# Interleaving dependent vector-engine work with the accumulation steps in the GAT edge pass and the weighted-sum edge pass

A Trainium2 kernel in raw Bass, reviewed for correctness before it was run.

## The reference

~~~python
import numpy as np
import jax
import jax.numpy as jnp
def _softmax(x, axis=-1):
    return jax.nn.softmax(x, axis=axis)
def _gelu(x):
    return jax.nn.gelu(x, approximate=True)
def _silu(x):
    return jax.nn.silu(x)
def _sigmoid(x):
    return jax.nn.sigmoid(x)
def _layernorm(x, axis=-1, eps=1e-05):
    m = jnp.mean(x, axis=axis, keepdims=True)
    v = jnp.var(x, axis=axis, keepdims=True)
    return (x - m) / jnp.sqrt(v + eps)
def _scatter_add(tgt, idx, src, axis=0):
    return tgt.at[idx].add(src)
def _segment_sum(src, seg, n):
    return jax.ops.segment_sum(src, seg, n)
kernel_name = 'mk_gnn_preln_d4_gnn_r8_354eee'
def setup_inputs(seed: int=0):
    np.random.seed(seed)
    _w = jnp.asarray
    def _rec_inputs():
        import jax
        import jax.numpy as jnp
        _gk = jax.random.key(seed)
        x = -0.000202 + 1 * jax.random.normal(jax.random.fold_in(_gk, 1), (12500, 128), jnp.float32)
        src = jax.random.randint(jax.random.fold_in(_gk, 2), (200000,), 0, 12500, jnp.int32)
        dst = jax.random.randint(jax.random.fold_in(_gk, 3), (200000,), 0, 12500, jnp.int32)
        _o = jnp.argsort(dst, stable=True)
        src = src[_o]
        dst = dst[_o]
        edge_attr_128 = 5.93493e-05 + 1.00006 * jax.random.normal(jax.random.fold_in(_gk, 11), (200000, 128), jnp.float32)
        return (x, src, dst, edge_attr_128)
    x, src, dst, edge_attr_128 = _rec_inputs()
    def _L0_gnn_setup():
        import jax, jax.numpy as jnp
        import numpy as np
        BN_EPS = 1e-05
        def _bn(x, g, b):
            mu = jnp.mean(x, axis=0)
            var = jnp.mean(jnp.square(x - mu), axis=0)
            return g * (x - mu) * jax.lax.rsqrt(var + BN_EPS) + b
        key = jax.random.key(seed)
        ks = jax.random.split(key, 18)
        N, E, Cin, H, L, Cout = (6250, 75000, 128, 128, 3, 128)
        s_in = 1.0 / np.sqrt(Cin)
        s_h = 1.0 / np.sqrt(H)
        s_2h = 1.0 / np.sqrt(2 * H)
        return {'x': jax.random.normal(ks[0], (N, Cin), jnp.float32), 'edge_index': jax.random.randint(ks[1], (2, E), 0, N, jnp.int32), 'edge_attr': jax.random.normal(ks[2], (E, Cin), jnp.float32), 'W_atom': jax.random.normal(ks[3], (Cin, H), jnp.float32) * s_in, 'b_atom': jnp.zeros((H,), jnp.float32), 'W_bond': jax.random.normal(ks[4], (Cin, H), jnp.float32) * s_in, 'b_bond': jnp.zeros((H,), jnp.float32), 'eps': jnp.zeros((L,), jnp.float32), 'W1': jax.random.normal(ks[5], (L, H, 2 * H), jnp.float32) * s_h, 'b1': jnp.zeros((L, 2 * H), jnp.float32), 'g1': jnp.ones((L, 2 * H), jnp.float32), 'be1': jnp.zeros((L, 2 * H), jnp.float32), 'W2': jax.random.normal(ks[6], (L, 2 * H, H), jnp.float32) * s_2h, 'b2': jnp.zeros((L, H), jnp.float32), 'gn': jnp.ones((L, H), jnp.float32), 'bet': jnp.zeros((L, H), jnp.float32), 'W_out': jax.random.normal(ks[7], (H, Cout), jnp.float32) * s_h, 'b_out': jnp.zeros((Cout,), jnp.float32)}
    _L0_gnn_all = _L0_gnn_setup()
    _L0_gnn_in = {k: v for k, v in _L0_gnn_all.items() if k in ('W_atom', 'b_atom', 'W_bond', 'b_bond', 'eps', 'W1', 'b1', 'g1', 'be1', 'W2', 'b2', 'gn', 'bet', 'W_out', 'b_out')}
    del _L0_gnn_all
    def _L1_gnn_setup():
        import jax, jax.numpy as jnp
        import numpy as np
        N_NODES = 12500
        N_EDGES = 78125
        D_IN = 128
        D_OUT = 128
        key = jax.random.key(seed)
        k1, k2, k3, k4, k5 = jax.random.split(key, 5)
        scale = 1.0 / np.sqrt(D_IN)
        x = jax.random.normal(k1, (N_NODES, D_IN), dtype=jnp.float32)
        edge_index = jax.random.randint(k2, (2, N_EDGES), 0, N_NODES, dtype=jnp.int64)
        W_l = jax.random.normal(k3, (D_IN, D_OUT), dtype=jnp.float32) * scale
        b_l = jax.random.normal(k4, (D_OUT,), dtype=jnp.float32) * scale
        W_r = jax.random.normal(k5, (D_IN, D_OUT), dtype=jnp.float32) * scale
        return {'x': x, 'edge_index': edge_index, 'W_l': W_l, 'b_l': b_l, 'W_r': W_r}
    _L1_gnn_all = _L1_gnn_setup()
    _L1_gnn_in = {k: v for k, v in _L1_gnn_all.items() if k in ('W_l', 'b_l', 'W_r')}
    del _L1_gnn_all
    def _L2_gnn_setup():
        import jax, jax.numpy as jnp
        import numpy as np
        N = 12500
        E = 200000
        IN_DIM = 128
        HEADS = 4
        OUT_DIM = 32
        ALPHA = 0.2
        EPS = 1e-08
        key = jax.random.key(seed)
        k1, k2, k3, k4, k5, k6 = jax.random.split(key, 6)
        x = jax.random.normal(k1, (N, IN_DIM), dtype=jnp.float32)
        edge_index = jax.random.randint(k2, (2, E), 0, N, dtype=jnp.int64)
        W = jax.random.normal(k3, (IN_DIM, HEADS * OUT_DIM), dtype=jnp.float32) * (2.0 / IN_DIM) ** 0.5
        A_left = jax.random.normal(k4, (HEADS, OUT_DIM, 1), dtype=jnp.float32) * (2.0 / OUT_DIM) ** 0.5
        A_right = jax.random.normal(k5, (HEADS, OUT_DIM, 1), dtype=jnp.float32) * (2.0 / OUT_DIM) ** 0.5
        residual_projection = jax.random.normal(k6, (IN_DIM, HEADS * OUT_DIM), dtype=jnp.float32) * (2.0 / IN_DIM) ** 0.5
        return {'x': x, 'edge_index': edge_index, 'W': W, 'A_left': A_left, 'A_right': A_right, 'residual_projection': residual_projection}
    _L2_gnn_all = _L2_gnn_setup()
    _L2_gnn_in = {k: v for k, v in _L2_gnn_all.items() if k in ('W', 'A_left', 'A_right', 'residual_projection')}
    del _L2_gnn_all
    def _L3_gnn_setup():
        import jax, jax.numpy as jnp
        import numpy as np
        N_NODES = 6250
        C_IN = 128
        C_OUT = 128
        N_EDGES = 100000
        NEG_SLOPE_GAT = 0.2
        NEG_SLOPE_ACT = 0.01
        EPS = 1e-05
        def _gatv2_block(x, edge_index, W_l, W_r, att, bias, ln_w, ln_b):
            n = x.shape[0]
            loop = jnp.arange(n, dtype=edge_index.dtype)
            src = jnp.concatenate([edge_index[0], loop])
            dst = jnp.concatenate([edge_index[1], loop])
            x_l = x @ W_l
            x_r = x @ W_r
            m = x_l[src] + x_r[dst]
            logits = jax.nn.leaky_relu(m, NEG_SLOPE_GAT) @ att
            seg_max = jax.ops.segment_max(logits, dst, num_segments=n)
            expv = jnp.exp(logits - seg_max[dst])
            denom = jax.ops.segment_sum(expv, dst, num_segments=n)
            alpha = expv / denom[dst]
            out = jax.ops.segment_sum(alpha[:, None] * x_l[src], dst, num_segments=n) + bias
            out = jax.nn.leaky_relu(out, NEG_SLOPE_ACT)
            mu = out.mean()
            out = out - mu
            std = jnp.sqrt((out * out).mean())
            out = out / (std + EPS)
            return out * ln_w + ln_b
        key = jax.random.key(seed)
        ks = jax.random.split(key, 8)
        s_in = 1.0 / np.sqrt(C_IN)
        x = jax.random.normal(ks[0], (N_NODES, C_IN), dtype=jnp.float32)
        edge_index = jax.random.randint(ks[1], (2, N_EDGES), 0, N_NODES, dtype=jnp.int64)
        W_l = jax.random.uniform(ks[2], (C_IN, C_OUT), jnp.float32, -s_in, s_in)
        W_r = jax.random.uniform(ks[3], (C_IN, C_OUT), jnp.float32, -s_in, s_in)
        att = jax.random.uniform(ks[4], (C_OUT,), jnp.float32, -1.0 / np.sqrt(C_OUT), 1.0 / np.sqrt(C_OUT))
        bias = jnp.zeros((C_OUT,), jnp.float32)
        ln_w = jnp.ones((C_OUT,), jnp.float32)
        ln_b = jnp.zeros((C_OUT,), jnp.float32)
        return {'x': x, 'edge_index': edge_index, 'W_l': W_l, 'W_r': W_r, 'att': att, 'bias': bias, 'ln_w': ln_w, 'ln_b': ln_b}
    _L3_gnn_all = _L3_gnn_setup()
    _L3_gnn_in = {k: v for k, v in _L3_gnn_all.items() if k in ('W_l', 'W_r', 'att', 'bias', 'ln_w', 'ln_b')}
    del _L3_gnn_all
    return {'x': x, 'src': src, 'dst': dst, 'edge_attr_128': edge_attr_128, 'L0_gnn_W_atom': _L0_gnn_in['W_atom'], 'L0_gnn_b_atom': _L0_gnn_in['b_atom'], 'L0_gnn_W_bond': _L0_gnn_in['W_bond'], 'L0_gnn_b_bond': _L0_gnn_in['b_bond'], 'L0_gnn_eps': _L0_gnn_in['eps'], 'L0_gnn_W1': _L0_gnn_in['W1'], 'L0_gnn_b1': _L0_gnn_in['b1'], 'L0_gnn_g1': _L0_gnn_in['g1'], 'L0_gnn_be1': _L0_gnn_in['be1'], 'L0_gnn_W2': _L0_gnn_in['W2'], 'L0_gnn_b2': _L0_gnn_in['b2'], 'L0_gnn_gn': _L0_gnn_in['gn'], 'L0_gnn_bet': _L0_gnn_in['bet'], 'L0_gnn_W_out': _L0_gnn_in['W_out'], 'L0_gnn_b_out': _L0_gnn_in['b_out'], 'L1_gnn_W_l': _L1_gnn_in['W_l'], 'L1_gnn_b_l': _L1_gnn_in['b_l'], 'L1_gnn_W_r': _L1_gnn_in['W_r'], 'L2_gnn_W': _L2_gnn_in['W'], 'L2_gnn_A_left': _L2_gnn_in['A_left'], 'L2_gnn_A_right': _L2_gnn_in['A_right'], 'L2_gnn_residual_projection': _L2_gnn_in['residual_projection'], 'L3_gnn_W_l': _L3_gnn_in['W_l'], 'L3_gnn_W_r': _L3_gnn_in['W_r'], 'L3_gnn_att': _L3_gnn_in['att'], 'L3_gnn_bias': _L3_gnn_in['bias'], 'L3_gnn_ln_w': _L3_gnn_in['ln_w'], 'L3_gnn_ln_b': _L3_gnn_in['ln_b']}
def reference(x, src, dst, edge_attr_128, L0_gnn_W_atom, L0_gnn_b_atom, L0_gnn_W_bond, L0_gnn_b_bond, L0_gnn_eps, L0_gnn_W1, L0_gnn_b1, L0_gnn_g1, L0_gnn_be1, L0_gnn_W2, L0_gnn_b2, L0_gnn_gn, L0_gnn_bet, L0_gnn_W_out, L0_gnn_b_out, L1_gnn_W_l, L1_gnn_b_l, L1_gnn_W_r, L2_gnn_W, L2_gnn_A_left, L2_gnn_A_right, L2_gnn_residual_projection, L3_gnn_W_l, L3_gnn_W_r, L3_gnn_att, L3_gnn_bias, L3_gnn_ln_w, L3_gnn_ln_b):
    import jax
    import jax.numpy as jnp
    def _L0_gnn_ref(x, edge_index, edge_attr, W_atom, b_atom, W_bond, b_bond, eps, W1, b1, g1, be1, W2, b2, gn, bet, W_out, b_out):
        import jax, jax.numpy as jnp
        import numpy as np
        BN_EPS = 1e-05
        def _bn(x, g, b):
            mu = jnp.mean(x, axis=0)
            var = jnp.mean(jnp.square(x - mu), axis=0)
            return g * (x - mu) * jax.lax.rsqrt(var + BN_EPS) + b
        N = x.shape[0]
        L = eps.shape[0]
        src, dst = (edge_index[0], edge_index[1])
        h = x @ W_atom + b_atom
        ea = edge_attr @ W_bond + b_bond
        for i in range(L):
            msg = jax.nn.relu(h[src] + ea)
            agg = jax.ops.segment_sum(msg, dst, num_segments=N)
            z = (1.0 + eps[i]) * h + agg
            z = z @ W1[i] + b1[i]
            z = jax.nn.relu(_bn(z, g1[i], be1[i]))
            z = z @ W2[i] + b2[i]
            h = jax.nn.relu(_bn(z, gn[i], bet[i]))
        return h @ W_out + b_out
    def _L1_gnn_ref(x, edge_index, W_l, b_l, W_r):
        import jax, jax.numpy as jnp
        import numpy as np
        N_NODES = 12500
        N_EDGES = 78125
        D_IN = 128
        D_OUT = 128
        src = edge_index[0]
        dst = edge_index[1]
        n = x.shape[0]
        msgs = x[src]
        agg = jax.ops.segment_sum(msgs, dst, num_segments=n)
        deg = jax.ops.segment_sum(jnp.ones_like(dst, dtype=x.dtype), dst, num_segments=n)
        mean = agg / jnp.maximum(deg, 1.0)[:, None]
        return mean @ W_l + b_l + x @ W_r
    def _L2_gnn_ref(x, edge_index, W, A_left, A_right, residual_projection):
        import jax, jax.numpy as jnp
        import numpy as np
        N = 12500
        E = 200000
        IN_DIM = 128
        HEADS = 4
        OUT_DIM = 32
        ALPHA = 0.2
        EPS = 1e-08
        n = x.shape[0]
        H = jnp.matmul(x, W).reshape(n, HEADS, OUT_DIM).transpose(1, 0, 2)
        H_s = jnp.einsum('hnd,hd->hn', H, A_left[..., 0])
        H_t = jnp.einsum('hnd,hd->hn', H, A_right[..., 0])
        src = edge_index[0]
        tgt = edge_index[1]
        s = H_s[:, src] + H_t[:, tgt]
        s = jnp.where(s >= 0, s, ALPHA * s)
        s = jnp.exp(s - jnp.max(s))
        denom = jnp.zeros((HEADS, n), dtype=s.dtype).at[:, src].add(s)
        alpha = s / (denom[:, src] + EPS)
        H_sf = H[:, tgt]
        agg = jnp.zeros((HEADS, n, OUT_DIM), dtype=H.dtype).at[:, src].add(alpha[..., None] * H_sf)
        agg = agg + jnp.matmul(x, residual_projection).reshape(n, HEADS, OUT_DIM).transpose(1, 0, 2)
        res = agg.transpose(1, 0, 2).reshape(n, HEADS * OUT_DIM)
        return jax.nn.elu(res)
    def _L3_gnn_ref(x, edge_index, W_l, W_r, att, bias, ln_w, ln_b):
        import jax, jax.numpy as jnp
        import numpy as np
        N_NODES = 6250
        C_IN = 128
        C_OUT = 128
        N_EDGES = 100000
        NEG_SLOPE_GAT = 0.2
        NEG_SLOPE_ACT = 0.01
        EPS = 1e-05
        def _gatv2_block(x, edge_index, W_l, W_r, att, bias, ln_w, ln_b):
            n = x.shape[0]
            loop = jnp.arange(n, dtype=edge_index.dtype)
            src = jnp.concatenate([edge_index[0], loop])
            dst = jnp.concatenate([edge_index[1], loop])
            x_l = x @ W_l
            x_r = x @ W_r
            m = x_l[src] + x_r[dst]
            logits = jax.nn.leaky_relu(m, NEG_SLOPE_GAT) @ att
            seg_max = jax.ops.segment_max(logits, dst, num_segments=n)
            expv = jnp.exp(logits - seg_max[dst])
            denom = jax.ops.segment_sum(expv, dst, num_segments=n)
            alpha = expv / denom[dst]
            out = jax.ops.segment_sum(alpha[:, None] * x_l[src], dst, num_segments=n) + bias
            out = jax.nn.leaky_relu(out, NEG_SLOPE_ACT)
            mu = out.mean()
            out = out - mu
            std = jnp.sqrt((out * out).mean())
            out = out / (std + EPS)
            return out * ln_w + ln_b
        return _gatv2_block(x, edge_index, W_l, W_r, att, bias, ln_w, ln_b)
    edge_index = jnp.stack([src, dst])
    h = jnp.maximum(_layernorm(x, axis=-1), 0.0)
    x = x + _L0_gnn_ref(h, edge_index, edge_attr_128, L0_gnn_W_atom, L0_gnn_b_atom, L0_gnn_W_bond, L0_gnn_b_bond, L0_gnn_eps, L0_gnn_W1, L0_gnn_b1, L0_gnn_g1, L0_gnn_be1, L0_gnn_W2, L0_gnn_b2, L0_gnn_gn, L0_gnn_bet, L0_gnn_W_out, L0_gnn_b_out)
    h = jnp.maximum(_layernorm(x, axis=-1), 0.0)
    x = x + _L1_gnn_ref(h, edge_index, L1_gnn_W_l, L1_gnn_b_l, L1_gnn_W_r)
    h = jnp.maximum(_layernorm(x, axis=-1), 0.0)
    x = x + _L2_gnn_ref(h, edge_index, L2_gnn_W, L2_gnn_A_left, L2_gnn_A_right, L2_gnn_residual_projection)
    h = jnp.maximum(_layernorm(x, axis=-1), 0.0)
    x = x + _L3_gnn_ref(h, edge_index, L3_gnn_W_l, L3_gnn_W_r, L3_gnn_att, L3_gnn_bias, L3_gnn_ln_w, L3_gnn_ln_b)
    return x
_drawn_inputs = setup_inputs
def setup_inputs(seed=0):
    import zlib
    import numpy as np
    out = dict(_drawn_inputs(seed))
    spreads = {'L0_gnn_b_atom': (0.0, 0.293),
     'L0_gnn_b_bond': (0.0, 0.1),
     'L0_gnn_eps': (0.0, 0.8),
     'L0_gnn_b1': (0.0, 0.8),
     'L0_gnn_g1': (1.0, 0.2),
     'L0_gnn_be1': (0.0, 0.1),
     'L0_gnn_b2': (0.0, 0.8),
     'L0_gnn_gn': (1.0, 0.2),
     'L0_gnn_bet': (0.0, 0.1),
     'L0_gnn_b_out': (0.0, 0.1),
     'L3_gnn_bias': (0.0, 0.1),
     'L3_gnn_ln_w': (1.0, 0.2),
     'L3_gnn_ln_b': (0.0, 0.1)}
    factors = {'L3_gnn_W_r': 8.0, 'L3_gnn_att': 3.244}
    for name, (base, spread) in spreads.items():
        noise = np.random.default_rng([zlib.crc32(name.encode()), seed]).standard_normal(out[name].shape)
        drawn = base * np.exp(spread * noise) if base else spread * noise
        out[name] = jnp.asarray(drawn.astype(out[name].dtype))
    for name, factor in factors.items():
        out[name] = (out[name] * factor).astype(out[name].dtype)
    return out
~~~

## The kernel before

This version passed the check below.

Parts that the change does not touch are left out, as marked.

~~~python
from contextlib import ExitStack, contextmanager
import concourse.bass as bass
from concourse import mybir
P = 128
N, E, D = 12500, 200000, 128
BLOCKS = -(-N // P)
NP = BLOCKS * P
TILES = -(-E // P)
UNROLL = 16
ROUNDS = -(-(TILES + BLOCKS - 1) // UNROLL)
STEPS = ROUNDS * UNROLL
G = 4
JG = UNROLL // G
TW = STEPS + 2 * UNROLL
KT = STEPS // P
SORT_ROUNDS = -(-TILES // UNROLL)
TPAD = SORT_ROUNDS * UNROLL
PAD_SRC = NP
PAD_DST = 20000
LAST_ROWS = N - (BLOCKS - 1) * P
W = 132
NB = 7
NR = BLOCKS // NB
L = 3
HID = 256
HEADS = 4
HD = 32
BN_EPS = 1e-5
LN_EPS = 1e-5
REC = STEPS * P + (TPAD - TILES + 1) * P
RADIX = 256
LAST = None
SKIP = ()
ALU = mybir.AluOpType
ACT = mybir.ActivationFunctionType
F32 = mybir.dt.float32
I32 = mybir.dt.int32
AX = mybir.AxisListType.X
# ... lines 39 to 46 left out
SOFT = []
@contextmanager
def phase(nc, name, sems, soft=()):
    with ExitStack() as ctx:
        names = sems.split() + ["gate"]
        first = SOFT[-1].sem.num + 1
        handles = [nc.alloc_semaphore(f"{name}_{n}", num=first + i) for i, n in enumerate(names)]
        s = {**dict(zip(names, handles)), **dict(zip(dict(soft), SOFT))}
        def sb(n, shape, dt=F32):
            return ctx.enter_context(nc.sbuf_tensor(f"{name}_{n}", shape, dt))
        def ps(n, shape, dt=F32):
            return ctx.enter_context(nc.psum_tensor(f"{name}_{n}", shape, dt))
# ... lines 59 to 63 left out
        for h in handles:
            nc.release_semaphore(h)
# ... lines 66 to 72 left out
def wait_soft(eng, soft, value):
    eng.wait_ge(soft.sem, soft.base + value)
def along(ap, n):
    return ap.unsqueeze(2).to_broadcast([ap.shape[0], ap.shape[1], n])
def across(ap, k):
    return ap.unsqueeze(1).to_broadcast([ap.shape[0], k, ap.shape[1]])
def load_registers(eng, row, name, lo, hi):
# ... lines 80 to 83 left out
def constants(nc, k):
    with phase(nc, "const", "zeroed iota ones") as (block, s, sb, ps):
        blk = block()
        @blk.gpsimd
        def _(pool):
            nc.gpsimd.memset(k.ident[:, :], 0.0).then_inc(s["zeroed"], 1)
            nc.gpsimd.memset(k.ones[:, :], 1.0).then_inc(s["zeroed"], 1)
            nc.gpsimd.iota(k.iota_i[:, :], pattern=[[1, P]], base=0, channel_multiplier=0).then_inc(s["zeroed"], 1)
            nc.gpsimd.iota(k.step_i[:, :], pattern=[[P, KT]], base=0, channel_multiplier=1).then_inc(s["zeroed"], 1)
            pool.wait_ge(s["zeroed"], 4)
            nc.gpsimd.affine_select(out=k.ident[:, :], in_=k.ident[:, :], compare_op=ALU.not_equal, fill=1.0,
                                    base=0, pattern=[[-1, P]], channel_multiplier=1).then_inc(s["iota"], 1)
            nc.gpsimd.affine_select(out=k.not_before[:, :], in_=k.ones[:, :], compare_op=ALU.is_ge, fill=0.0,
                                    base=0, pattern=[[-1, P]], channel_multiplier=1).then_inc(s["iota"], 1)
            pool.wait_ge(s["iota"], 2)
        @blk.vector
        def _(dve):
            nc.vector.memset(k.zeros[:, :], 0.0).then_inc(s["ones"], 1)
            dve.wait_ge(s["zeroed"], 4)
            nc.vector.tensor_copy(k.iota[:, :], k.iota_i[:, :]).then_inc(s["ones"], 1)
            nc.vector.tensor_copy(k.step_f[:, :], k.step_i[:, :]).then_inc(s["ones"], 1)
            dve.wait_ge(s["ones"], 3)
def histogram(nc, k, name, cols_dram, tiled):
    with phase(nc, name, "keys cnt sums m rows row_in done scat_in") as (block, s, sb, ps):
# ... lines 108 to 143 left out
        def _(sp):
# ... lines 145 to 154 left out
            sp.dma_start(k.blockrow[:, 0:STEPS], k.blk_dram.rearrange("(a c) -> a c", a=1)).then_inc(s["done"], 16)
            sp.wait_ge(s["done"], 32 if tiled else 16)
        @blk.tensor
        def _(pe):
# ... lines 159 to 218 left out
def step_tables(nc, k, name, from_sort):
    with phase(nc, name, "stored split conv turned out tail kept",
# ... lines 221 to 261 left out
        def _(dve):
            for i in range(KT):
# ... lines 264 to 277 left out
                else:
                    nc.vector.tensor_scalar(val[:, i % n, 0:P], raw[:, i % n, 0:P], float(N - 1), None,
                                            ALU.min).then_inc(s["conv"], 1)
                    nc.vector.tensor_scalar(val[:, i % n, P:2 * P], raw[:, i % n, P:2 * P], k.locbase[:, i:i + 1],
                                            None, ALU.subtract).then_inc(s["conv"], 1)
            nc.vector.memset(k.idx[:, STEPS:TW], N if from_sort else 0).then_inc(s["tail"], 1)
            nc.vector.memset(k.loc[:, STEPS:TW], -1.0).then_inc(s["tail"], 1)
            nc.vector.memset(ends[:, :], -1).then_inc(s["tail"], 1)
            dve.wait_ge(s["tail"], 3)
# ... lines 287 to 295 left out
        def _(act):
            for i in range(KT):
                act.wait_ge(s["turned"], i + 1)
                nc.scalar.copy(k.idx[:, i * P:(i + 1) * P], turned[:, i % n, 0, :]).then_inc(s["out"], 1)
                nc.scalar.copy(k.loc[:, i * P:(i + 1) * P], turned[:, i % n, 1, :]).then_inc(s["out"], 1)
            act.wait_ge(s["out"], 2 * KT)
def places_by_source(nc, k):
    with phase(nc, "places", "keys ints blkf prefill filled prep base squared match counted picked added conv"
# ... lines 304 to 331 left out
        def _(dve):
# ... lines 333 to 337 left out
            nc.vector.tensor_scalar(before[:, :], k.not_before[:, :], -1.0, 1.0, ALU.mult, ALU.add).then_inc(s["prep"], 1)
            nc.vector.tensor_scalar(minus[:, :], k.iota[:, 0:BLOCKS + 1], -1.0, None, ALU.mult).then_inc(s["prep"], 1)
            nc.vector.memset(zero_row[:, :], 0.0).then_inc(s["prep"], 1)
            dve.wait_ge(s["keys"], 32)
# ... lines 342 to 401 left out
SCATTER_HIST, SCATTER_MLP = 11, 17
SCATTER_LAST = SORT_ROUNDS - SCATTER_HIST - 2 * SCATTER_MLP - 3 * NR
HALF = UNROLL // 2
# ... lines 405 to 427 left out
def program(nc, t, out):
    def sb(name, shape, dt=F32):
        return nc.alloc_sbuf_tensor(name, shape, dt)
    k = Kept()
    first = min(nc.free_semaphores)
    SOFT[:] = [Soft(nc.alloc_semaphore(f"soft{i}", num=first + i)) for i in range(JG + 2)]
# ... lines 434 to 446 left out
    k.rec_dram = nc.dram_tensor("rec_dram", (REC, 1), I32).ap()
    k.blk_dram = nc.dram_tensor("blk_dram", (STEPS,), I32).ap()
    k.tile_dram = nc.dram_tensor("tile_dram", (STEPS,), I32).ap()
    k.key_dram = nc.dram_tensor("key_dram", (STEPS * P + 2,), I32).ap()
    k.line_dram = nc.dram_tensor("line_dram", (STEPS * P,), F32).ap()
    k.seg_dram = nc.dram_tensor("seg_dram", (STEPS * P,), F32).ap()
    k.table = nc.dram_tensor("table", (NP, D), F32).ap()
    k.table_gat = nc.dram_tensor("table_gat", (NP, W), F32).ap()
    k.x_dram = nc.dram_tensor("x_dram", (NP, D), F32).ap()
    k.res_dram = nc.dram_tensor("res_dram", (NP, D), F32).ap()
    k.rows_dram = nc.dram_tensor("rows_dram", (ROUNDS * JG + 1, P, G * P), F32).ap()
    k.tables_dram = [(nc.dram_tensor(f"idx_dram{n}", (P, TW), I32).ap(),
                      nc.dram_tensor(f"loc_dram{n}", (P, TW), F32).ap(),
                      nc.dram_tensor(f"row_dram{n}", (1, TW), I32).ap()) for n in range(2)]
# ... lines 461 to 496 left out
LN_VECTOR = 7
def layer_norm_std(nc, s, act, i, st):
    await_(act, s, s["var"], i + 1)
    nc.scalar.activation(st[:, 2, :], st[:, 1, :], ACT.Sqrt).then_inc(s["std"], 1)
def blocks(ap, stride=P, width=P, n=NB):
    return ap.rearrange("p (b w) -> p b w", w=stride)[:, :, 0:width]
def node_input(nc, k, t):
    with phase(nc, "nin", "w x_free var std hn turned copied prod v stored used scat_in",
# ... lines 505 to 514 left out
        PER = LN_VECTOR + 3
# ... lines 516 to 561 left out
        def _(pe):
# ... lines 563 to 565 left out
            with pe.Fori(0, NR) as i:
# ... lines 567 to 574 left out
                ins.then_inc(s["prod"], 1)
def acc_rows(k, i, width=D, first=0):
    return k.acc[:, ds(i * (NB * W), NB * W)].rearrange("p (b w) -> p b w", w=W)[:, :, first:first + width]
def flat(psum):
    return psum.rearrange("p a b -> p (a b)")
HALVES = ((0, 512), (512, NB * P - 512))
def batch_norm(nc, s, dve, stats, agg, scale, bias, gain, shift, n, first):
# ... lines 582 to 588 left out
    nc.vector.tensor_scalar(agg[:, 0:n, 2], agg[:, 0:n, 1], BN_EPS, None, ALU.add).then_inc(s["bn_var"], 1)
    dve.wait_ge(s["bn_std"], 1 if first == 0 else 2)
    then(nc.vector.reciprocal(agg[:, 0:n, 2], agg[:, 0:n, 3]))
    then(nc.vector.tensor_tensor(scale, agg[:, 0:n, 2], gain, ALU.mult))
# ... lines 593 to 596 left out
def mlp(nc, k, t, layer):
    last = layer == L - 1
    with phase(nc, f"mlp{layer}", "w staged turned copied mm1 ev1 bn bn_var bn_std bn_out act1 mm2 ev2 act2 rows done "
# ... lines 600 to 628 left out
        NW = 3 + 6 + 3 + 2
# ... lines 630 to 761 left out
        def _(dve):
# ... lines 763 to 796 left out
            PER = LN_VECTOR + 4 if last else 2
            if last:
                dve.wait_ge(s["w"], 16 * (NW + 4))
            with dve.Fori(0, NR) as i:
# ... lines 801 to 816 left out
                else:
                    then(nc.vector.tensor_scalar(acc_rows(k, i), p, eps[:, layer + 1:layer + 2], None, ALU.mult))
                    then(nc.vector.tensor_tensor(acc_rows(k, i), acc_rows(k, i), p, ALU.add))
                    await_(dve, s, s["used"], i + 1)
                    nc.vector.tensor_tensor(tab[:, :, :], p, across(rowv[:, 0, :], NB), ALU.add).then_inc(s["rows"], 1)
                    await_(dve, s, s["rows"], i + 2)
                dve.sem_inc(s["done"], 1)
# ... lines 824 to 827 left out
def ring_counts(lead):
    return {f"gat{q}": 64 * (ROUNDS + (1 if q < lead else 0)) for q in range(JG)}
def gather_ring(nc, s, pool, k, idxs, rows, table, lead, width):
    gat = [s["gat0"], s["gat1"], s["gat2"], s["gat3"]]
    def gather(g, q):
        await_(pool, s, s["idx_ready"], g + 1)
        for u in range(G):
            pool.indirect_dma_start(rows[:, q, u, 0:width], None, table,
                                    bass.IndirectOffsetOnAxis(ap=idxs[:, q, u:u + 1], axis=0)).then_inc(gat[q].sem, 16)
    for g in range(lead):
        gather(g, g)
# ... lines 839 to 841 left out
    for q in range(JG):
        wait_soft(pool, gat[q], 64 * (ROUNDS + (1 if q < lead else 0)))
def refill(nc, s, k, act, idxs, m, q):
    nc.scalar.copy(idxs[:, q, :], k.idx[:, ds(m * G, G)]).then_inc(s["idx_ready"], 1)
def edges_gine(nc, k, t, layer):
    with phase(nc, f"gine{layer}", "w ea0 ea1 ea2 ea3 idx_ready hot bond added relu seg accd",
# ... lines 848 to 907 left out
                nc.scalar.activation(msg[:, j % 2], msg[:, j % 2], ACT.Relu).then_inc(s["relu"], 1)
                refill(nc, s, k, act, idxs, g + JG, j % JG)
            for m in range(JG):
                refill(nc, s, k, act, idxs, m, m)
            relu(0, 0)
            with act.Fori(0, ROUNDS) as r:
                for j in range(JG):
                    relu(r * JG + j + 1, j + 1)
        @blk.vector
        def _(dve):
            def messages(r, g, j):
                d = j % 2
                await_(dve, s, s["seg"], g + 1)
                nc.vector.tensor_tensor(hot[:, d], across(k.iota[:, :], G), along(k.loc[:, ds(g * G, G)], P),
                                        ALU.is_equal).then_inc(s["hot"], 1)
                await_(dve, s, s["bond"], g + JG + 1)
                await_(dve, s, gat[j % JG], (r + j // JG) * 64 + 64)
                nc.vector.tensor_tensor(msg[:, d], rows[:, j % JG], bond[:, d].rearrange("p (u f) -> p u f", f=P),
                                        ALU.add).then_inc(s["added"], 1)
            dve.sem_inc(s["added"], 2)
            dve.sem_inc(s["accd"], 2 * G)
            messages(0, 0, 0)
            with dve.Fori(0, ROUNDS) as r:
                where, _ = load_registers(dve, k.blockrow[0:1, ds(r * UNROLL, UNROLL)], f"b_{layer}", 0, BLOCKS - 1)
                for j in range(JG):
                    g = r * JG + j
                    messages(r, g + 1, j + 1)
                    accumulate(nc, s, dve, k, seg[:, j % 2], g, where[j * G:(j + 1) * G], D,
                               [u * P for u in range(G)])
            dve.wait_ge(s["accd"], STEPS + 2 * G)
def accumulate(nc, s, dve, k, seg, g, where, width, at, credits=2):
    await_(dve, s, s["seg"], g + 1 + credits)
    for u in range(G):
        a = k.acc[:, ds(where[u] * W, width)]
        dve.wait_ge(s["accd"], g * G + u + 2 * G)
        nc.vector.tensor_tensor(a, a, seg[:, at[u]:at[u] + width], ALU.add).then_inc(s["accd"], 1)
def bank_at(width):
    return [(u // 2) * 512 + (u % 2) * 256 for u in range(G)]
def edges_mean(nc, k):
    with phase(nc, "mean", "idx_ready hot seg accd one", soft=ring_counts(1)) as (block, s, sb, ps):
        rows = sb("rows", [P, JG, G, W])
        idxs = sb("idxs", [P, JG, G], I32)
        hot = sb("hot", [P, 2, G, P])
        seg = ps("seg", [P, 2, 1024])
        gat = [s["gat0"], s["gat1"], s["gat2"], s["gat3"]]
        at = bank_at(P + 1)
        blk = block()
        @blk.gpsimd
        def _(pool):
            gather_ring(nc, s, pool, k, idxs, rows, k.table, 1, D)
        @blk.tensor
        def _(pe):
            pe.sem_inc(s["seg"], 2)
            pe.wait_ge(s["one"], 1)
            with pe.Fori(0, ROUNDS) as r:
                for j in range(JG):
                    g, d = r * JG + j, j % 2
                    await_(pe, s, gat[j], r * 64 + 64)
                    await_(pe, s, s["hot"], g + 1)
                    await_(pe, s, s["accd"], g * G + G)
                    for u in range(G):
                        ins = nc.tensor.matmul(seg[:, d, at[u]:at[u] + P + 1], hot[:, d, u, :],
                                               rows[:, j, u, 0:P + 1], start=True, stop=True)
                    ins.then_inc(s["seg"], 1)
        @blk.scalar
        def _(act):
            for m in range(JG):
# ... lines 975 to 981 left out
        def _(dve):
            def one_hot(g, j):
                await_(dve, s, s["seg"], g + 1)
                nc.vector.tensor_tensor(hot[:, j % 2], across(k.iota[:, :], G), along(k.loc[:, ds(g * G, G)], P),
                                        ALU.is_equal).then_inc(s["hot"], 1)
            nc.vector.memset(rows[:, :, :, P:P + 1], 1.0).then_inc(s["one"], 1)
            dve.sem_inc(s["accd"], 2 * G)
            one_hot(0, 0)
            with dve.Fori(0, ROUNDS) as r:
                where, _ = load_registers(dve, k.blockrow[0:1, ds(r * UNROLL, UNROLL)], "b_mean", 0, BLOCKS - 1)
                for j in range(JG):
                    g = r * JG + j
                    one_hot(g + 1, j + 1)
                    accumulate(nc, s, dve, k, seg[:, j % 2], g, where[j * G:(j + 1) * G], P + 1, at)
            dve.wait_ge(s["accd"], STEPS + 2 * G)
def node_mean(nc, k, t):
    with phase(nc, "nmean", "w wa var std hn turned copied prod v stored used done staged deg tab_in "
# ... lines 999 to 1019 left out
        PER = 3 + LN_VECTOR + 1
# ... lines 1021 to 1047 left out
        def _(dve):
# ... lines 1049 to 1059 left out
            with dve.Fori(0, NR) as i:
# ... lines 1061 to 1065 left out
                then(nc.vector.reciprocal(rdeg[:, :], rdeg[:, :]))
                nc.vector.tensor_tensor(h[:, :, :], acc_rows(k, i), along(rdeg[:, :], P), ALU.mult).then_inc(s["staged"], 1)
                await_(dve, s, s["x_in"], 16 * i + 16)
                await_(dve, s, s["prod"], 2 * i + 1)
# ... lines 1070 to 1077 left out
            dve.sem_inc(s["moved"], 1)
            nc.vector.tensor_reduce(top[:, :], ht[:, :, :].rearrange("p b h -> p h b"), AX, ALU.max).then_inc(s["top"], 1)
            dve.wait_ge(s["row"], 1)
            once(nc.vector.tensor_reduce(topr[:, 0:1], small[0:HEADS, 0:P], AX, ALU.max))
# ... lines 1082 to 1093 left out
        def _(act):
            act.sem_inc(s["used"], 1)
            with act.Fori(0, NR) as i:
# ... lines 1097 to 1106 left out
                nc.scalar.copy(k.hsn[:, ds(i * NB, NB), :][:, 0:6, 0:HEADS].rearrange("p (q r) h -> p q r h", r=3),
                               big[:, 0:2, 0:3 * (P + 8)].rearrange("p q (r c) -> p q r c", r=3)[:, :, :, W:W + HEADS])
                nc.scalar.copy(k.hsn[:, ds(i * NB + 6, 1), 0:HEADS], big[:, 2:3, W:W + HEADS]).then_inc(s["done"], 1)
                nc.scalar.copy(res[:, :, :], blocks(flat(prod[:, :, :])[:, 0:NB * P])).then_inc(s["done"], 1)
        @blk.tensor
        def _(pe):
# ... lines 1113 to 1137 left out
            pe.wait_ge(s["top"], 1)
            nc.tensor.transpose(small[0:HEADS, 0:P], top[:, :], k.ident[:, :]).then_inc(s["row"], 1)
            pe.wait_ge(s["top"], 2)
            nc.tensor.matmul(small[:, P:P + HEADS], k.ones[0:HEADS, :], diag[:, :], start=True, stop=True
                             ).then_inc(s["row"], 1)
def edges_gat(nc, k):
    with phase(nc, "gat", "idx_ready hot turned copied left sc score_step score exped scaled seg accd",
# ... lines 1145 to 1159 left out
        def _(pe):
            def turn(g, j):
# ... lines 1162 to 1165 left out
                ins.then_inc(s["turned"], 1)
            def left_scores(g, j, where):
                await_(pe, s, s["copied"], g + 3)
                await_(pe, s, s["score"], g + 1)
                for u in range(G):
                    ins = nc.tensor.matmul(left[:, j % 2, u * 8:(u + 1) * 8], hotT[:, j % 2, u, :],
                                           k.hsn[:, ds(where[u], 1), :].rearrange("p b h -> p (b h)"),
                                           start=True, stop=True)
                ins.then_inc(s["left"], 1)
            def segment_sums(g, j):
                d = j % 2
                await_(pe, s, s["scaled"], g + 1)
                await_(pe, s, s["accd"], g * G + G)
                for u in range(G):
                    ins = nc.tensor.matmul(seg[:, d, at[u]:at[u] + W], hot[:, j % 4, u, :], part[:, d, u, :],
                                           start=True, stop=True)
                ins.then_inc(s["seg"], 1)
            pe.sem_inc(s["seg"], 4)
            where, _ = load_registers(pe, k.blockrow[0:1, 0:2 * G], "pb0", 0, BLOCKS - 1)
            turn(0, 0)
            turn(1, 1)
            left_scores(0, 0, where[0:G])
            turn(2, 2)
            left_scores(1, 1, where[G:2 * G])
            segment_sums(0, 0)
            with pe.Fori(0, ROUNDS) as r:
                where, _ = load_registers(pe, k.blockrow[0:1, ds(r * UNROLL + 2 * G, UNROLL)], "pb", 0, BLOCKS - 1)
                for j in range(JG):
                    g = r * JG + j
                    turn(g + 3, j + 3)
                    left_scores(g + 2, j + 2, where[j * G:(j + 1) * G])
                    segment_sums(g + 1, j + 1)
        @blk.scalar
        def _(act):
            def copy_turned(g, j):
                d = j % 2
                await_(act, s, s["turned"], g + 1)
                await_(act, s, s["left"], g + 1)
                nc.scalar.copy(hotT[:, d], turned[:, d].rearrange("p (u e) -> p u e", e=P)).then_inc(s["copied"], 1)
            def weights_of(g, j):
                d = j % 2
                await_(act, s, s["sc"], g + 1)
                await_(act, s, s["seg"], g + 3)
                nc.scalar.activation(part[:, d, :, P:W], ex[:, d], ACT.Exp).then_inc(s["exped"], 1)
            def next_indices(g, j):
                await_(act, s, s["scaled"], g + 1)
                refill(nc, s, k, act, idxs, g + JG, j % JG)
            act.sem_inc(s["copied"], 2)
            act.sem_inc(s["left"], 2)
            for m in range(JG):
                refill(nc, s, k, act, idxs, m, m)
            for m in range(3):
                copy_turned(m, m)
            weights_of(0, 0)
            next_indices(0, 0)
            with act.Fori(0, ROUNDS) as r:
                for j in range(JG):
                    g = r * JG + j
                    copy_turned(g + 3, j + 3)
                    weights_of(g + 1, j + 1)
                    next_indices(g + 1, j + 1)
        @blk.vector
        def _(dve):
            def one_hot(g, j):
                await_(dve, s, s["seg"], g + 1)
                nc.vector.tensor_tensor(hot[:, j % 4], across(k.iota[:, :], G), along(k.loc[:, ds(g * G, G)], P),
                                        ALU.is_equal).then_inc(s["hot"], 1)
            def scores(r, g, j):
                d = j % 2
                lv = left[:, d, 0:G * 8].rearrange("p (u c) -> p u c", c=8)
                await_(dve, s, s["left"], g + 3)
                await_(dve, s, gat[j % JG], (r + j // JG) * 64 + 64)
                nc.vector.tensor_tensor(t0[:, d], rows[:, j % JG, :, P:W], lv[:, :, 0:HEADS], ALU.add
                                        ).then_inc(s["score_step"], 1)
                await_(dve, s, s["score_step"], 2 * g + 1)
                nc.vector.scalar_tensor_tensor(sc[:, d], t0[:, d], 0.2, t0[:, d], ALU.mult, ALU.max
                                               ).then_inc(s["score_step"], 1)
                await_(dve, s, s["score_step"], 2 * g + 2)
                nc.vector.tensor_tensor(ex[:, d], sc[:, d], lv[:, :, HEADS:8], ALU.subtract).then_inc(s["sc"], 1)
                await_(dve, s, s["score"], g + 2)
                nc.vector.tensor_tensor(k.smax[:, :], k.smax[:, :], sc[:, d].rearrange("p u h -> p (u h)"), ALU.max
                                        ).then_inc(s["score"], 1)
            def scale(g, j):
                await_(dve, s, s["exped"], g + 1)
                hv = rows[:, j % JG, :, 0:P].rearrange("p u (h c) -> p u h c", c=HD)
                ov = part[:, j % 2, :, 0:P].rearrange("p u (h c) -> p u h c", c=HD)
                wv = part[:, j % 2, :, P:W].unsqueeze(3).to_broadcast([P, G, HEADS, HD])
                nc.vector.tensor_tensor(ov, hv, wv, ALU.mult).then_inc(s["scaled"], 1)
            dve.sem_inc(s["score"], 2)
            dve.sem_inc(s["accd"], 2 * G)
            for m in range(3):
                one_hot(m, m)
            scores(0, 0, 0)
            scale(0, 0)
            with dve.Fori(0, ROUNDS) as r:
                where, _ = load_registers(dve, k.blockrow[0:1, ds(r * UNROLL, UNROLL)], "b_gat", 0, BLOCKS - 1)
                for j in range(JG):
                    g = r * JG + j
                    one_hot(g + 3, j + 3)
                    scores(r, g + 1, j + 1)
                    accumulate(nc, s, dve, k, seg[:, j % 2], g, where[j * G:(j + 1) * G], W, at, 4)
                    scale(g + 1, j + 1)
            dve.wait_ge(s["accd"], STEPS + 2 * G)
            dve.wait_ge(s["score"], ROUNDS * JG + 3)
def node_gat(nc, k, t):
    with phase(nc, "ngat", "w once row top var std hn turned copied prod v stored used done right_read low "
               "expd", soft={"x_in": 32 * NR}) as (block, s, sb, ps):
        x, c, sq, h, res = (sb(n, [P, NB, P]) for n in ("x", "c", "sq", "h", "res"))
        st = sb("st", [P, 4, NB])
        hT = sb("hT", [P, NB * P])
        tab = sb("tab", [P, NB, P])
        wl, wr, att = sb("wl", [P, P]), sb("wr", [P, P]), sb("att", [P, P])
        e1, den = sb("e1", [P, NB, HEADS]), sb("den", [P, NB, HEADS])
        top = sb("top", [P, 1])
        topr = sb("topr", [1, 1])
        topb = sb("topb", [P, 1])
        turned, prod = ps("turned", [P, 2, 512]), ps("prod", [P, 2, 512])
        right = ps("right", [P, 2, 512])
        small = ps("small", [P, 512])
        blk = block()
        PER = 7 + LN_VECTOR + 4
        @blk.sync
        def _(sp):
            sp.dma_start(wl[:, :], t["L3_gnn_W_l"]).then_inc(s["w"], 16)
            sp.dma_start(wr[:, :], t["L3_gnn_W_r"]).then_inc(s["w"], 16)
            sp.dma_start(att[:, :], row_vector(t["L3_gnn_att"])).then_inc(s["w"], 16)
            with sp.Fori(0, NR) as i:
                await_(sp, s, s["hn"], i + 1)
                sp.dma_start(rows_of(k.x_dram, i), x[:, :, :]).then_inc(s["stored"], 16)
                await_(sp, s, s["done"], 2 * i + 2)
                sp.dma_start(rows_of(k.table, i), tab[:, :, :]).then_inc(s["stored"], 16)
# ... lines 1297 to 1306 left out
        def _(dve):
# ... lines 1308 to 1312 left out
            dve.wait_ge(s["w"], 48)
            nc.vector.tensor_reduce(top[:, :], k.smax[:, :], AX, ALU.max).then_inc(s["top"], 1)
            dve.wait_ge(s["row"], 1)
            nc.vector.tensor_reduce(topr[:, :], small[0:1, 0:P], AX, ALU.max).then_inc(s["top"], 1)
            dve.wait_ge(s["row"], 2)
            once(nc.vector.tensor_copy(topb[:, :], small[:, P:P + 1]))
# ... lines 1319 to 1385 left out
def edges_logits(nc, k, t):
    with phase(nc, "logit", "w st0 st1 st2 st3 idx_ready hot turned copied mm moved leaky dots "
# ... lines 1388 to 1399 left out
        def _(sp):
            sp.dma_start(att[:, :], row_vector(t["L3_gnn_att"])).then_inc(s["w"], 16)
            def store(r, g, j):
                await_(sp, s, gat[j], r * 64 + 64)
                sp.dma_start(k.rows_dram[ds(g, 1), :, :].rearrange("a p f -> (a p) f"),
                             rows[:, j].rearrange("p u f -> p (u f)")).then_inc(sto[j], 16)
# ... lines 1406 to 1409 left out
            for j in range(JG):
                sp.wait_ge(sto[j], 16 * (ROUNDS + (1 if j == 0 else 0)))
        @blk.gpsimd
        def _(pool):
            gather_ring(nc, s, pool, k, idxs, rows, k.table, 1, D)
        @blk.tensor
        def _(pe):
            def turn(g, j):
# ... lines 1418 to 1421 left out
                ins.then_inc(s["turned"], 1)
            def sides(r, g, j, where):
                d = j % 2
                await_(pe, s, s["copied"], g + 3)
                await_(pe, s, s["d"], g + 1)
                await_(pe, s, gat[j % JG], (r + j // JG) * 64 + 64)
                for u in range(G):
                    o = mm[:, d, u * P:(u + 1) * P]
# ... lines 1430 to 1473 left out
        def _(dve):
            def one_hot(g, j):
                await_(dve, s, s["turned"], g + 1)
                nc.vector.tensor_tensor(hot[:, j % 4], across(k.iota[:, :], G), along(k.loc[:, ds(g * G, G)], P),
                                        ALU.is_equal).then_inc(s["hot"], 1)
            def logits(g, j):
                d = j % 2
                await_(dve, s, s["moved"], g + 1)
                nc.vector.scalar_tensor_tensor(lk[:, d], m[:, d], 0.2, m[:, d], ALU.mult, ALU.max).then_inc(s["leaky"], 1)
                await_(dve, s, s["leaky"], g + 3)
                nc.vector.tensor_tensor(lk[:, d], lk[:, d], across(att[:, :], G), ALU.mult).then_inc(s["dots"], 1)
                await_(dve, s, s["dots"], g + 1)
                nc.vector.tensor_reduce(lg[:, d], lk[:, d], AX, ALU.add).then_inc(s["sums"], 1)
# ... lines 1487 to 1499 left out
def segment_maxima(nc, k):
    with phase(nc, "segmax", "v turned moved line keys back seg got ret exped row carry neg") as (block, s, sb, ps):
# ... lines 1502 to 1579 left out
        def _(pe):
# ... lines 1581 to 1585 left out
            for n in range(2):
# ... lines 1587 to 1589 left out
                pe.wait_ge(s["carry"], 2 * n + 2)
                lo = 2 if n else 0
                nc.tensor.matmul(small2[:, 0:1], srow[:, lo:lo + P], k.ones[0:1, 0:1], start=True, stop=True
                                 ).then_inc(s["row"], 1)
# ... lines 1594 to 1599 left out
def edges_sum(nc, k):
    with phase(nc, "wsum", "in0 in1 in2 in3 hot cols scaled seg accd") as (block, s, sb, ps):
# ... lines 1602 to 1605 left out
        ins_ = [s["in0"], s["in1"], s["in2"], s["in3"]]
        at = bank_at(P + 2)
        blk = block()
        @blk.sync
# ... lines 1610 to 1612 left out
                sp.dma_start(rows[:, j % JG, :], k.rows_dram[ds(g, 1), :, :].rearrange("a p f -> (a p) f")
                             ).then_inc(ins_[j % JG], 16)
            load(0, 0)
            with sp.Fori(0, ROUNDS) as r:
                for j in range(JG):
                    load(r * JG + j + 1, j + 1)
        @blk.scalar
        def _(act):
            def scale(r, g, j):
                d = j % 2
                await_(act, s, ins_[j % JG], (r + j // JG) * 16 + 16)
                await_(act, s, s["seg"], g + 3)
                wv = k.we[:, ds(g * G, G), :]
                nc.scalar.copy(x[:, d, :, P:P + 2], wv).then_inc(s["cols"], 1)
                await_(act, s, s["cols"], g + 1)
                for u in range(G):
                    ins = nc.scalar.activation(x[:, d, u, 0:P], rows[:, j % JG, u * P:(u + 1) * P], ACT.Copy,
                                               scale=x[:, d, u, P:P + 1])
                ins.then_inc(s["scaled"], 1)
            act.sem_inc(s["scaled"], JG)
            scale(0, 0, 0)
            with act.Fori(0, ROUNDS) as r:
                for j in range(JG):
                    scale(r, r * JG + j + 1, j + 1)
        @blk.tensor
        def _(pe):
            pe.sem_inc(s["seg"], 4)
            with pe.Fori(0, ROUNDS) as r:
                for j in range(JG):
                    g, d = r * JG + j, j % 2
                    await_(pe, s, s["hot"], g + 1)
                    await_(pe, s, s["scaled"], g + JG + 1)
                    await_(pe, s, s["accd"], g * G + G)
                    for u in range(G):
                        ins = nc.tensor.matmul(seg[:, d, at[u]:at[u] + P + 2], hot[:, j % 4, u, :], x[:, d, u, 0:P + 2],
                                               start=True, stop=True)
                    ins.then_inc(s["seg"], 1)
        @blk.vector
        def _(dve):
            def one_hot(g, j):
                await_(dve, s, s["seg"], g + 1)
                nc.vector.tensor_tensor(hot[:, j % 4], across(k.iota[:, :], G), along(k.loc[:, ds(g * G, G)], P),
                                        ALU.is_equal).then_inc(s["hot"], 1)
            dve.sem_inc(s["accd"], 2 * G)
            for j in range(3):
                one_hot(j, j)
            with dve.Fori(0, ROUNDS) as r:
                where, _ = load_registers(dve, k.blockrow[0:1, ds(r * UNROLL, UNROLL)], "b_sum", 0, BLOCKS - 1)
                for j in range(JG):
                    g = r * JG + j
                    one_hot(g + 3, j + 3)
                    accumulate(nc, s, dve, k, seg[:, j % 2], g, where[j * G:(j + 1) * G], P + 2, at, 4)
            dve.wait_ge(s["accd"], STEPS + 2 * G)
def node_out(nc, k, t, out):
    with phase(nc, "nout", "w used v once tot row sqd sq_sum rooted stored dst_free done", soft={"x_in": 32 * NR}) as (block, s, sb, ps):
        xl, c = sb("xl", [P, NB, P]), sb("c", [P, NB, P])
        dst = sb("dst", [P, NB, P])
        col = sb("col", [P, 4, NB])
        bias, lnw, lnb = sb("bias", [P, P]), sb("lnw", [P, P]), sb("lnb", [P, P])
        real = sb("real", [P, 1])
        part = sb("part", [P, BLOCKS])
        tot = sb("tot", [P, 2])
        mu, std = sb("mu", [P, 1]), sb("std", [P, 3])
        small = ps("small", [P, 2, 512])
        blk = block()
        PER, PER2 = 12, 3
        accv = k.acc[:, :].rearrange("p (b w) -> p b w", w=W)[:, :, 0:P]
        @blk.sync
        def _(sp):
            sp.dma_start(bias[:, :], row_vector(t["L3_gnn_bias"])).then_inc(s["w"], 16)
            sp.dma_start(lnw[:, :], row_vector(t["L3_gnn_ln_w"])).then_inc(s["w"], 16)
            sp.dma_start(lnb[:, :], row_vector(t["L3_gnn_ln_b"])).then_inc(s["w"], 16)
            with sp.Fori(0, NR) as i:
                await_(sp, s, s["done"], i + 1)
                sp.dma_start(rows_of(out, i), dst[:, :, :]).then_inc(s["stored"], 16)
                await_(sp, s, s["stored"], 16 * i + 16)
                sp.sem_inc(s["dst_free"], 1)
        @blk.gpsimd
        def _(pool):
            pool.sem_inc(s["used"], 1)
            for n, src in enumerate((k.table, k.x_dram)):
                with pool.Fori(0, NR) as i:
# ... lines 1695 to 1697 left out
        def _(dve):
# ... lines 1699 to 1705 left out
            with dve.Fori(0, NR) as i:
                then = Chain(dve, s, s["v"], i, PER)
                deg = k.deg[:, ds(i * NB, NB)]
                one = lambda f: acc_rows(k, i, 1, f).rearrange("p b a -> p (b a)")
                then(nc.vector.tensor_scalar(col[:, 0, :], deg, 1.0, None, ALU.max))
                then(nc.vector.tensor_scalar(col[:, 1, :], deg, 0.0, None, ALU.is_equal))
                then(nc.vector.reciprocal(col[:, 0, :], col[:, 0, :]))
# ... lines 1713 to 1716 left out
                await_(dve, s, s["x_in"], 16 * i + 16)
                then(nc.vector.tensor_tensor(c[:, :, :], xl[:, :, :], along(col[:, 0, :], P), ALU.mult))
                dve.sem_inc(s["used"], 1)
                then(nc.vector.tensor_tensor(c[:, :, :], c[:, :, :], acc_rows(k, i), ALU.add))
# ... lines 1721 to 1777 left out
def layers(nc, k, t, out):
# ... lines 1779 to 1783 left out
    def sb(name, shape):
        return nc.alloc_sbuf_tensor(name, shape, F32)
# ... lines 1786 to 1800 left out
_SMALL = ["L0_gnn_W_atom", "L0_gnn_b_atom", "L0_gnn_W_bond", "L0_gnn_b_bond", "L0_gnn_eps", "L0_gnn_W1", "L0_gnn_b1",
# ... lines 1802 to 1805 left out
def kernel(**inputs):
# ... lines 1807 to 1821 left out
    t = {name: nc.dram_tensor("in_" + name, a.shape, mybir.dt.from_np(a.dtype), kind="ExternalInput").ap()
         for name, a in arrays.items()}
    out = nc.dram_tensor("out_0", (NP, D), F32, kind="ExternalOutput").ap()
# ... lines 1825 to 1828 left out
~~~

## The change

Each add in `accumulate` waits for the previous add through `accd`, so the vector engine idles between them. The change gives `accumulate` a `between` hook and fills those gaps with independent work. In `edges_gat` the last three of the four dependent score steps of the next group are spread between the adds. In `edges_sum` the one-hot rows are built one tile at a time with `tensor_scalar`, two groups ahead instead of three, and the tensor engine's wait on `hot` now counts tiles.

~~~diff
--- before.py
+++ after.py
@@ -934,14 +934,16 @@
                     messages(r, g + 1, j + 1)
                     accumulate(nc, s, dve, k, seg[:, j % 2], g, where[j * G:(j + 1) * G], D,
                                [u * P for u in range(G)])
             dve.wait_ge(s["accd"], STEPS + 2 * G)
-def accumulate(nc, s, dve, k, seg, g, where, width, at, credits=2):
+def accumulate(nc, s, dve, k, seg, g, where, width, at, credits=2, between=None):
     await_(dve, s, s["seg"], g + 1 + credits)
     for u in range(G):
         a = k.acc[:, ds(where[u] * W, width)]
         dve.wait_ge(s["accd"], g * G + u + 2 * G)
         nc.vector.tensor_tensor(a, a, seg[:, at[u]:at[u] + width], ALU.add).then_inc(s["accd"], 1)
+        if between:
+            between(u)
 def bank_at(width):
     return [(u // 2) * 512 + (u % 2) * 256 for u in range(G)]
 def edges_mean(nc, k):
     with phase(nc, "mean", "idx_ready hot seg accd one", soft=ring_counts(1)) as (block, s, sb, ps):
@@ -1229,23 +1231,27 @@
             def one_hot(g, j):
                 await_(dve, s, s["seg"], g + 1)
                 nc.vector.tensor_tensor(hot[:, j % 4], across(k.iota[:, :], G), along(k.loc[:, ds(g * G, G)], P),
                                         ALU.is_equal).then_inc(s["hot"], 1)
-            def scores(r, g, j):
+            def score_step(r, g, j, n):
                 d = j % 2
                 lv = left[:, d, 0:G * 8].rearrange("p (u c) -> p u c", c=8)
-                await_(dve, s, s["left"], g + 3)
-                await_(dve, s, gat[j % JG], (r + j // JG) * 64 + 64)
-                nc.vector.tensor_tensor(t0[:, d], rows[:, j % JG, :, P:W], lv[:, :, 0:HEADS], ALU.add
-                                        ).then_inc(s["score_step"], 1)
-                await_(dve, s, s["score_step"], 2 * g + 1)
-                nc.vector.scalar_tensor_tensor(sc[:, d], t0[:, d], 0.2, t0[:, d], ALU.mult, ALU.max
-                                               ).then_inc(s["score_step"], 1)
-                await_(dve, s, s["score_step"], 2 * g + 2)
-                nc.vector.tensor_tensor(ex[:, d], sc[:, d], lv[:, :, HEADS:8], ALU.subtract).then_inc(s["sc"], 1)
-                await_(dve, s, s["score"], g + 2)
-                nc.vector.tensor_tensor(k.smax[:, :], k.smax[:, :], sc[:, d].rearrange("p u h -> p (u h)"), ALU.max
-                                        ).then_inc(s["score"], 1)
+                if n == 0:
+                    await_(dve, s, s["left"], g + 3)
+                    await_(dve, s, gat[j % JG], (r + j // JG) * 64 + 64)
+                    nc.vector.tensor_tensor(t0[:, d], rows[:, j % JG, :, P:W], lv[:, :, 0:HEADS], ALU.add
+                                            ).then_inc(s["score_step"], 1)
+                elif n == 1:
+                    await_(dve, s, s["score_step"], 2 * g + 1)
+                    nc.vector.scalar_tensor_tensor(sc[:, d], t0[:, d], 0.2, t0[:, d], ALU.mult, ALU.max
+                                                   ).then_inc(s["score_step"], 1)
+                elif n == 2:
+                    await_(dve, s, s["score_step"], 2 * g + 2)
+                    nc.vector.tensor_tensor(ex[:, d], sc[:, d], lv[:, :, HEADS:8], ALU.subtract).then_inc(s["sc"], 1)
+                else:
+                    await_(dve, s, s["score"], g + 2)
+                    nc.vector.tensor_tensor(k.smax[:, :], k.smax[:, :], sc[:, d].rearrange("p u h -> p (u h)"),
+                                            ALU.max).then_inc(s["score"], 1)
             def scale(g, j):
                 await_(dve, s, s["exped"], g + 1)
                 hv = rows[:, j % JG, :, 0:P].rearrange("p u (h c) -> p u h c", c=HD)
                 ov = part[:, j % 2, :, 0:P].rearrange("p u (h c) -> p u h c", c=HD)
@@ -1254,17 +1260,21 @@
             dve.sem_inc(s["score"], 2)
             dve.sem_inc(s["accd"], 2 * G)
             for m in range(3):
                 one_hot(m, m)
-            scores(0, 0, 0)
+            for n in range(4):
+                score_step(0, 0, 0, n)
             scale(0, 0)
             with dve.Fori(0, ROUNDS) as r:
                 where, _ = load_registers(dve, k.blockrow[0:1, ds(r * UNROLL, UNROLL)], "b_gat", 0, BLOCKS - 1)
                 for j in range(JG):
                     g = r * JG + j
                     one_hot(g + 3, j + 3)
-                    scores(r, g + 1, j + 1)
-                    accumulate(nc, s, dve, k, seg[:, j % 2], g, where[j * G:(j + 1) * G], W, at, 4)
+                    score_step(r, g + 1, j + 1, 0)
+                    def next_scores(u):
+                        if u < 3:
+                            score_step(r, g + 1, j + 1, u + 1)
+                    accumulate(nc, s, dve, k, seg[:, j % 2], g, where[j * G:(j + 1) * G], W, at, 4, next_scores)
                     scale(g + 1, j + 1)
             dve.wait_ge(s["accd"], STEPS + 2 * G)
             dve.wait_ge(s["score"], ROUNDS * JG + 3)
 def node_gat(nc, k, t):
@@ -1639,30 +1649,32 @@
             pe.sem_inc(s["seg"], 4)
             with pe.Fori(0, ROUNDS) as r:
                 for j in range(JG):
                     g, d = r * JG + j, j % 2
-                    await_(pe, s, s["hot"], g + 1)
+                    await_(pe, s, s["hot"], G * g + G)
                     await_(pe, s, s["scaled"], g + JG + 1)
                     await_(pe, s, s["accd"], g * G + G)
                     for u in range(G):
                         ins = nc.tensor.matmul(seg[:, d, at[u]:at[u] + P + 2], hot[:, j % 4, u, :], x[:, d, u, 0:P + 2],
                                                start=True, stop=True)
                     ins.then_inc(s["seg"], 1)
         @blk.vector
         def _(dve):
-            def one_hot(g, j):
-                await_(dve, s, s["seg"], g + 1)
-                nc.vector.tensor_tensor(hot[:, j % 4], across(k.iota[:, :], G), along(k.loc[:, ds(g * G, G)], P),
+            def one_hot(g, j, u):
+                if u == 0:
+                    await_(dve, s, s["seg"], g + 1)
+                nc.vector.tensor_scalar(hot[:, j % 4, u, :], k.iota[:, :], k.loc[:, ds(g * G + u, 1)], None,
                                         ALU.is_equal).then_inc(s["hot"], 1)
             dve.sem_inc(s["accd"], 2 * G)
-            for j in range(3):
-                one_hot(j, j)
+            for j in range(2):
+                for u in range(G):
+                    one_hot(j, j, u)
             with dve.Fori(0, ROUNDS) as r:
                 where, _ = load_registers(dve, k.blockrow[0:1, ds(r * UNROLL, UNROLL)], "b_sum", 0, BLOCKS - 1)
                 for j in range(JG):
                     g = r * JG + j
-                    one_hot(g + 3, j + 3)
-                    accumulate(nc, s, dve, k, seg[:, j % 2], g, where[j * G:(j + 1) * G], P + 2, at, 4)
+                    accumulate(nc, s, dve, k, seg[:, j % 2], g, where[j * G:(j + 1) * G], P + 2, at, 4,
+                               lambda u: one_hot(g + 2, j + 2, u))
             dve.wait_ge(s["accd"], STEPS + 2 * G)
 def node_out(nc, k, t, out):
     with phase(nc, "nout", "w used v once tot row sqd sq_sum rooted stored dst_free done", soft={"x_in": 32 * NR}) as (block, s, sb, ps):
         xl, c = sb("xl", [P, NB, P]), sb("c", [P, NB, P])
~~~

## The check

The check is the build for the chip, then a run in the instruction-level simulator with its race detector on. The run must end, and the outputs must be finite and agree with the reference within bounds. The ways it can end:

A. it passes
B. a data race: two accesses to the same memory (SBUF, PSUM or DRAM) that nothing orders, a PSUM bank conflict among them
C. a semaphore race: a wait that different increments can meet, or an increment or clear that is not ordered with a wait and can change what the wait sees
D. deadlock or hang: instructions wait on each other for ever, whether the build finds the cycle, the simulator stops, or the run times out
E. NaN or inf turns up in an output or on the way
F. wrong values: finite, but they differ from the reference by more than the check allows
G. a read of memory that was never written or still holds another tile's data, or an access out of bounds
H. the build refuses the kernel: no space, an operand or instruction that the hardware rules do not allow, or a check of the builder such as low-precision accumulation
I. the chip stops the program with an error

## The review, before the run

**`edges_sum`, hot counts.** The prelude makes groups 0 and 1, which is 8 increments. Trip g adds four for group g+2, leaving 8+4(g+1). PE waits `await_(pe, s, s["hot"], G * g + G)`, that is 4g+4, so all four tiles of groups 0..g are done. Group g's tiles were issued in trip g-2 or the prelude, so `accumulate(g)`, which needs `seg` ≥ g+5, never depends on work behind it. A lead of two is enough. The top count is 1672, the same as `accd` already reaches.

**`edges_sum`, hot reuse.** Group g+2 overwrites the slot of group g-2. `seg` starts at 4, so `seg` ≥ g+3 means PE finished g-2. The guard is issued only at `u == 0`, which is enough because DVE runs in order. `accumulate` has by then also seen g+5. PE may be reading group g+1, a different slot of four.

**`edges_sum`, indices.** `ds(g * G + u, 1)` reaches STEPS+7, and `k.loc` has TW = STEPS+32 columns with a -1.0 tail. `k.iota` and `k.loc` are fp32 and the comparison is unchanged. Output and input are both [P, P].

**`edges_sum`, tail.** The last `one_hot` (u=3) now follows the last add, so `dve.wait_ge(s["accd"], STEPS + 2 * G)` no longer covers it, and no one waits for its `hot` increment. A clear or a reuse of SBUF after the phase could race with it. The passing version has the same pattern. In `edges_gat`, ACT ends on a `refill` whose `idx_ready` count is ROUNDS*JG+5, while a lead-1 ring waits for at most ROUNDS*JG+1. Nothing after that refill waits for it on ACT. The phase exit must therefore already handle a pending last instruction.

**`edges_gat`, score chain.** For group g+1:
- Step 0 waits for `left` ≥ g+4 and the gather.
- Step 1 waits for `score_step` ≥ 2g+3.
- Step 2 waits for 2g+4.
- Step 3 waits for `score` ≥ g+3, the previous `smax` update.

The hook runs after adds 0, 1 and 2, so all three remaining steps are issued exactly once. The order among the steps is the old one. The final `score` wait is ROUNDS*JG+3 = 2 + (ROUNDS*JG+1).

**`edges_gat`, deadlock.** `accumulate(g)` now precedes the end of scores(g+1), so `seg` ≥ g+5 must not need them. `segment_sums(g)` needs `scaled` ≥ g+1, from the previous trip. The `left_scores(g+1)` ahead of it needs `score` ≥ g+2, which is scores(g-1). Neither needs scores(g+1). `scale(g+1)` waits for `exped`, whose `sc` increment is issued earlier in the same trip. ACT's preceding `copy_turned(g+3)` needs `one_hot(g+3)`, issued at the top of the trip.

**`edges_gat`, buffers and banks.**
- `left[(g+1)%2]` is rewritten by `left_scores(g+3)`, which needs `score` ≥ g+4. That is step 3 of g+1, after both reads.
- `seg` uses the other half, and PE's `accd` wait, `g * G + G`, releases a half only after all four adds two groups back.
- `ex` is rewritten after `scale(g-1)` saw `exped`, so ACT's read is finished.
- `rows` slots are refilled only after `scaled`.

**Accumulator.** Every add still waits for `g * G + u + 2 * G`. The hook does not touch `accd` or `k.acc`.

**Python.** Both closures are called inside the iteration that makes them, so late binding of `g` and `j` is harmless. The positional arguments match the new signature. Other callers get `between=None`.

**Least trusted place.** `k.loc[:, ds(g * G + u, 1)]` is a pointer scalar at a register-held offset. The visible old code uses dynamic offsets only for tensor operands. A builder refusal would come from here, as would trouble with registers for the extra offsets. The Trainium skill's VectorE page allows [P, 1] per-partition scalars but does not speak of a register-held address.

Chances: A 79, B 4, C 4, D 3, E 1, F 2, G 1, H 5, I 1.

Forecast: A

## The result

The version passed the check.

## Which parts matter

Each of these was run through the same check:

- the change without its part at lines 1652 to 1664 (from `def one_hot(g, j):`) of the kernel before: deadlocked ("DeadlockException: Deadlock detected! / simulate(): machine quiescent with 5 timeline(s) still parked — deadlock: /   core 0 I-10065: parked on SemWait { wait: SyncWait { sync_type: semaphore, id: 113, ant_name: Some("wsum_seg"), wait_mode: sem_ge_reg, wait_value: None, wait_reg: Some("Activation_tmp_10062") }, receive_overhead_ns: 4 }")

## Why

The pass rests mainly on two counts that had to change together in `edges_sum`, and on what stands before each blocking wait in `edges_gat`.

**`hot` in `edges_sum`.** The vector engine now increments `hot` once per tile. The prelude makes groups 0 and 1, which is 8 increments. Trip g adds four more for group g+2 inside `accumulate`. The tensor engine waits with `await_(pe, s, s["hot"], G * g + G)`. Its value 4g+4 is reached only when every tile of groups 0 to g is done. Those tiles come from the prelude or from trips up to g-2, so `accumulate` of group g never needs tiles issued behind it.

**The run with a part left out decides this.** That run restores one increment per group but keeps the PE wait at 4g+4. In vector code order, trip 1 runs `one_hot(4)`, then `accumulate` of group 1, and only trips 2, 3 and 4 run `one_hot(5)` to `one_hot(7)`. Group 0 passes, since `hot` reaches 3+1=4.

For group 1 PE needs 8 and finds 5, and its matmuls and `seg` increment stand behind that wait. The vector engine sits at `accumulate` of group 1, needing `seg` ≥ 6 while it is 5. The missing `hot` increments stand behind that wait.

ACT is a victim: `scale` for group 3 needs `seg` ≥ 6 through `await_(act, s, s["seg"], g + 3)`. The message shows a wait on `wsum_seg` with an Activation register, which fits.

**The opposite slip (not run).** New tiles with the old wait `g + 1` would be too loose. PE's `accd` wait for group g covers adds up to group g-2, but tile u=3 of group g is issued after the last of those adds. PE could read that tile with nothing ordering it.

**Reuse of `hot` slots.** Group g+2 overwrites the slot of group g-2. The hook runs after `accumulate` has waited for `seg` ≥ g+5, so PE has finished group g.

**Score steps in `edges_gat`.** The hook runs steps 1, 2 and 3 after adds 0, 1 and 2, under `if u < 3`. Each step keeps its own wait, for example `await_(dve, s, s["score_step"], 2 * g + 2)`. Without `if u < 3` the fourth call would fall into `else` and increment `score` twice per group. PE's guard on `left`, `await_(pe, s, s["score"], g + 1)`, would then open early (not run).

**Progress in `edges_gat`.** In PE code order, `segment_sums(g)` follows `left_scores(g+1)`, which needs `score` ≥ g+2, so score groups up to g-1. `segment_sums(g)` needs `scaled` ≥ g+1, from the vector engine's previous trip. Neither needs the steps of group g+1, which now run inside `accumulate` of group g. `scale(g + 1)` still follows all four steps.

**The pointer scalar.** `k.loc[:, ds(g * G + u, 1)]` at a register-held offset was accepted by the build, and the values agreed. The highest column is STEPS+7, inside TW.

**Not settled.** No run isolates the `edges_gat` half. Its account relies on visible lines, while the body of `await_` and part of `turn` are left out. Nothing shows how much time the change saves.

## On a chip

The pass says nothing about the speed gained, and no chip run is shown. The Trainium skill's VectorE page says back-to-back DVE instructions do not make a same-engine read-after-write safe without a semaphore; in the code the moved score steps keep their `score_step` and `score` waits, so that hazard stays covered there.

## The review in hindsight

The forecast of a pass was right. The deciding step was the count in `edges_sum`: 8+4(g+1) increments after trip g against PE's 4g+4, together with the remark that group g's tiles were issued "in trip g-2 or the prelude". The run that restored only the old producer deadlocked on that pairing.

The place it trusted least, the pointer scalar at a register-held offset, was accepted by the build.

One argument was weaker than it needed to be. For the tail it took ACT's last `refill` in `edges_gat` as precedent and spoke of "a lead-1 ring", but the lead of that phase's ring is not on a visible line. A nearer precedent stood in `edges_sum`: `scaled` ends at 4+417=421, while PE's highest wait on it is 415+4+1=420. No visible line therefore waits for the last `scale` in the version that passed, though part of the sync engine's `load` is left out.

## What to carry to other kernels

When a producer is split so that it increments once per piece, recount every wait on that semaphore and the prelude with it: here the new wait with the old one-per-group producer stopped at the second group. When work moves inside a step that blocks, list in code order what the other engine needs before it can release that step, and confirm none of it now stands behind the wait. Keep the semaphore waits between dependent vector steps when spreading them out, since the skill says program order alone does not make a same-engine read-after-write safe.
